# A change to a kernel

A Trainium2 kernel in raw Bass. Each change is traced through the code before it is run; then its result is given, and at the end why.

## The inputs

From the reference program:

~~~python
kernel_name = 'mk_decoder_preln_d2_seqx_r4_70a530'
~~~

The reference program's inputs, by name, type and shape:

~~~text
x: float32 [8, 256, 256]
ctx_1024: float32 [8, 256, 256]
mask_BxS2_ik0: int32 [8, 256]
L0_attn_Wq: float32 [256, 256]
L0_attn_Wk: float32 [256, 256]
L0_attn_Wv: float32 [256, 256]
L0_attn_Wo: float32 [256, 256]
L0_xattn_igate_w: float32 [4, 768]
L0_xattn_igate_b: float32 [4]
L0_xattn_fgate_w: float32 [4, 768]
L0_xattn_fgate_b: float32 [4]
L0_xattn_out_w: float32 [256]
L0_ffn_Wq: float32 [512, 256]
L0_ffn_keys: float32 [4, 128, 2, 64]
L0_ffn_down_embed: float32 [4096, 256]
L0_ffn_up_embed: float32 [4096, 256]
L0_ffn_Wg: float32 [1024, 256]
L0_ffn_Wu: float32 [1024, 256]
L0_ffn_Wd: float32 [256, 1024]
L1_attn_Wk: float32 [256, 256]
L1_attn_Wq: float32 [256, 256]
L1_attn_Wv: float32 [256, 256]
L1_xattn_Wq: float32 [256, 1024]
L1_xattn_Wk: float32 [256, 256]
L1_xattn_Wv: float32 [256, 256]
L1_xattn_Wo: float32 [1024, 256]
L1_ffn_Wqkv: float32 [6, 256, 3072]
L1_ffn_q_scale: float32 [6, 64]
L1_ffn_k_scale: float32 [6, 64]
L1_ffn_Wo: float32 [6, 1024, 256]
L1_ffn_ln_g: float32 [6, 256]
L1_ffn_ln_b: float32 [6, 256]
L1_ffn_W1: float32 [6, 256, 1364]
L1_ffn_b1: float32 [6, 1364]
L1_ffn_W2: float32 [6, 682, 256]
L1_ffn_b2: float32 [6, 256]
~~~

## The kernel

This version passes the check below. Parts that the changes do not touch are left out, as marked.

~~~python
import numpy as np
from contextlib import ExitStack
from dataclasses import dataclass
import concourse.bass as bass
from concourse import mybir
F32 = mybir.dt.float32
BF16 = mybir.dt.bfloat16
I32 = mybir.dt.int32
U32 = mybir.dt.uint32
ALU = mybir.AluOpType
ACT = mybir.ActivationFunctionType
AX = mybir.AxisListType.X
P = 128
BATCH, SEQ, D = 8, 256, 256
TILES = SEQ // P
# ... lines 16 to 25 left out
def first_layers(nc, xall, x_loaded, ident, ident_bf, shared, dram):
    H4, DH = 4, 64
# ... lines 28 to 30 left out
    HALF = TOPK // 2
    HALVES = 2 * GROUPS
    RH = 4
# ... lines 34 to 37 left out
    HP = P // 2
# ... lines 39 to 191 left out
    ACC_ORDER = [piece for piece, n in pieces("tensor") if n == 0 and piece in TO_ACC]
    ctx = ExitStack()
    with ctx:
        def sb(name, shape, dt=F32):
            return ctx.enter_context(nc.sbuf_tensor("f_" + name, shape, dt))
        def sem(name):
            return ctx.enter_context(nc.semaphore("f_" + name))
# ... lines 199 to 216 left out
        pairs = sb("pairs", [P, HP])
# ... lines 218 to 259 left out
        rows = sb("rows", [P, RH, HALF, 2 * D])
# ... lines 261 to 281 left out
        bank = [ctx.enter_context(nc.psum_tensor(f"fp{i}", [P, 512], F32)) for i in range(BANKS)]
# ... lines 283 to 329 left out
        def _(sp):
# ... lines 331 to 334 left out
            def b_ctx(n):
                wait(sp, ps_full, max(Slot(x, n - 1).full for x in ("b_cT", "b_h0", "b_h1")) if n > 0 else 0)
                sp.dma_start(ctx_b[:, :, :], dram["ctx"][n].rearrange("(t p) d -> p t d", p=P)).then_inc(ctx_loaded, 16)
                for t in range(TILES):
                    sp.dma_start(ctx_one[:, t, :, 0:DH], dram["ctx"][n, t * P:(t + 1) * P, :].rearrange("p (h d) -> p h d", h=H4)).then_inc(ctx_loaded, 16)
            def e_ctx(n):
                wait(sp, ps_full, Slot("e_cT", n - 1).full if n > 0 else 0)
                sp.dma_start(ctx_e[:, :, :], dram["ctx"][n].rearrange("(t p) d -> p t d", p=P)).then_inc(ctx_e_loaded, 16)
# ... lines 343 to 462 left out
        def _(pe):
# ... lines 464 to 561 left out
            def b_q(pair):
                def scores(n):
# ... lines 564 to 597 left out
            def c_s(t):
                def scores(n):
# ... lines 600 to 622 left out
            def c_y(half):
                def down(n):
                    first, final = ACC_ORDER[0] == f"c_y{half}", ACC_ORDER[-1] == f"c_y{half}"
# ... lines 626 to 635 left out
            def c_up(j):
                def add_rows(n):
                    first, final = ACC_ORDER[0] == f"c_up{j}", ACC_ORDER[-1] == f"c_up{j}"
# ... lines 639 to 705 left out
            def e_w_(n):
# ... lines 707 to 712 left out
                both = pooled[:, :, :].rearrange("p k n -> p (k n)")
# ... lines 714 to 787 left out
        def _(act):
            F = nc.scalar.activation
            chain = Chain(act, act_step)
            def copy_of(name, dst, readers, width=512, parts=P):
                def copy(n):
                    s = Slot(name, n)
                    act.wait_ge(ps_full, s.full)
                    wait(act, ps_full, last_before(name, n, readers))
                    F(dst, s.bank[0:parts, 0:width], ACT.Copy).then_inc(s.taken, 1)
# ... lines 797 to 928 left out
        def _(dve):
            V = nc.vector
            chain = Chain(dve, dve_step)
            def copy_of(name, dst, readers, width=512, parts=P):
                def copy(n):
                    s = Slot(name, n)
                    dve.wait_ge(ps_full, s.full)
                    wait(dve, ps_full, last_before(name, n, readers))
                    V.tensor_copy(dst, s.bank[0:parts, 0:width]).then_inc(s.taken, 1)
                return copy
            def stats_of(s):
                def x_written(n):
                    if s == "a":
                        dve.wait_ge(x_loaded[n], 16)
                    elif s in "bde":
                        slot = Slot({"b": "a_y", "d": "c_fold", "e": "d_o"}[s], n)
                        dve.wait_ge(slot.taken, slot.after)
                    else:
                        dve.wait_ge(b_added, n + 1)
                def measure(n):
# ... lines 949 to 956 left out
                    V.tensor_scalar(var_eps[:, :], mv[:, :, 1], 1e-5, None, ALU.add).then_inc(stats[s], 1)
# ... lines 958 to 965 left out
            def add_tiles(name):
                def add(n):
                    s = Slot(name, n)
                    dve.wait_ge(ps_full, s.full)
                    x = xall[:, n, :, :]
                    V.tensor_tensor(x, s.bank[:, :].rearrange("p (t d) -> p t d", t=TILES), x, ALU.add).then_inc(s.taken, 1)
                return add
            def a_z(n):
# ... lines 974 to 978 left out
                V.scalar_tensor_tensor(flat(a_p[:, :, :]), s.bank[:, 0:SEQ], 0.25, flat(block_mask[:, :, :]), ALU.mult, ALU.add).then_inc(s.taken, 1)
# ... lines 980 to 986 left out
            def b_g(n):
# ... lines 988 to 991 left out
                V.tensor_scalar(g_in[:, :], s.bank[0:H4, 0:SEQ], gate_b[0:H4, :], None, ALU.add)
                V.tensor_scalar(g_raw[32:36, :], s.bank[32:36, 0:SEQ], gate_b[32:36, :], None, ALU.add).then_inc(gates_raw, 1)
                dve.wait_ge(gates_raw, n + 1)
                dve.sem_inc(s.taken, 1)
            def b_scan(n):
# ... lines 997 to 999 left out
                chain.link(V.tensor_tensor_scan(g_e[:, :], g_f[:, :], zeros[:, :], 0.0, ALU.add, ALU.add))
                chain.link(V.tensor_tensor(g_in[:, 1:SEQ], g_in[:, 1:SEQ], g_e[:, 0:SEQ - 1], ALU.subtract))
                chain.link(V.tensor_tensor_scan(g_top[:, :], g_in[:, :], zeros[:, :], -BIG, ALU.max, ALU.add))
                V.tensor_tensor(g_f[:, :], g_e[:, :], g_top[:, :], ALU.add).then_inc(gates_top, 1)
# ... lines 1004 to 1013 left out
            def b_h(t):
                def invert(n):
# ... lines 1016 to 1018 left out
                    sums = s.bank[:, 0:H4 * (DH + 1)].rearrange("p (h d) -> p h d", h=H4)[:, :, DH]
                    th = slice(t * H4, (t + 1) * H4)
# ... lines 1021 to 1024 left out
                    chain.link(V.tensor_scalar(inv[:, th], norm[:, th], 1e-8, None, ALU.add))
                    V.reciprocal(inv[:, th], inv[:, th]).then_inc(b_inverted, 1)
                return invert
            def b_centre(n):
                dve.wait_ge(b_summed, TILES * (n + 1))
                wait(dve, b_shifted, n)
                V.tensor_scalar(b_mean[:, :], b_sum[:, :], -1.0 / DH, None, ALU.mult).then_inc(b_meant, 1)
            def b_spread(n):
                dve.wait_ge(b_squared, n + 1)
                V.tensor_scalar(b_var[:, :], b_squares[:, :], 1.0 / DH, 1e-5, ALU.mult, ALU.add).then_inc(b_spread_, 1)
# ... lines 1035 to 1038 left out
            def b_add(n):
# ... lines 1040 to 1043 left out
                V.tensor_tensor(x, by_tile, x, ALU.add).then_inc(b_added, 1)
# ... lines 1045 to 1057 left out
            def c_pair(n):
# ... lines 1059 to 1062 left out
                chain.link(V.tensor_tensor(pair[:, :, :, :], best[:, 0].rearrange("p g (i a) -> p g i a", a=1).broadcast_to([P, GROUPS, TOPK, TOPK]),
                                           best[:, 1].rearrange("p g (a j) -> p g a j", a=1).broadcast_to([P, GROUPS, TOPK, TOPK]), ALU.add))
# ... lines 1065 to 1070 left out
            def pick_of(xy):
# ... lines 1072 to 1076 left out
                chain.link(V.tensor_reduce(picked[:, xy, :], pick[:, :, :], AX, ALU.add))
# ... lines 1078 to 1082 left out
            def c_pick1(n):
                pick_of(1)
                chain.link(V.scalar_tensor_tensor(expertf[:, :], picked[:, 0, :], float(NK), picked[:, 1, :], ALU.mult, ALU.add))
# ... lines 1086 to 1090 left out
            def c_weight(n):
                dve.wait_ge(sm_exped, n + 1)
                chain.link(V.tensor_reduce(sm_sum[:, :], sm_e[:, :, :], AX, ALU.add))
                chain.link(V.reciprocal(sm_inv[:, :], sm_sum[:, :]))
                chain.link(V.scalar_tensor_tensor(weight[:, n % 2, :, :], sm_e[:, :, :], 0.5, sm_inv[:, :].rearrange("p (g a) -> p g a", a=1).broadcast_to([P, GROUPS, TOPK]), ALU.mult, ALU.mult))
            def c_dot(j):
                def dot(n):
# ... lines 1098 to 1100 left out
                    for k in range(HALF):
                        last = V.tensor_tensor_reduce(rows[:, j % RH, k, 0:D], hc[:, n % 2, j // (HALVES // TILES), :], rows[:, j % RH, k, 0:D], 1.0, 0.0,
                                                      ALU.mult, ALU.add, dots[:, j % 2, k:k + 1])
                    last.then_inc(dotted, 1)
                return dot
            def c_coef(j):
                g, r = j // 2, slice(j % 2 * HALF, (j % 2 + 1) * HALF)
                def coefficients(n):
# ... lines 1109 to 1111 left out
                    chain.link(V.scalar_tensor_tensor(coef[:, b, :], tanhs[:, b, :], 1.0, dots[:, b, :], ALU.add, ALU.mult))
# ... lines 1113 to 1115 left out
            def c_m(i):
                def gate(n):
                    s = Slot(f"c_m{i}", n)
                    dve.wait_ge(m_tanhed, MC * n + i + 1)
                    chain.link(V.scalar_tensor_tensor(mT[:, i, :], mT[:, i, :], 1.0, s.bank[:, 0:SEQ], ALU.add, ALU.mult))
# ... lines 1121 to 1133 left out
            def d_o(n):
                s = Slot("d_o", n)
                dve.wait_ge(ps_full, s.full)
                for t in range(TILES):
                    x = xall[:, n, t, :]
                    last = V.scalar_tensor_tensor(x, s.bank[:, t * D:(t + 1) * D], d_inv[:, t:t + 1], x, ALU.mult, ALU.add)
                last.then_inc(s.taken, 1)
            def e_hT(n):
# ... lines 1142 to 1144 left out
                V.tensor_reduce(flat(pooled[:, 0:KC, :]), s.bank[:, :].rearrange("p (kb j) -> p kb j", j=BLK), AX, ALU.add).then_inc(e_pooled, 1)
# ... lines 1146 to 1162 left out
            def e_low(n):
                chain.link(V.tensor_tensor(e_p[:, :, :], e_p[:, :, :], each(shut, 2), ALU.add))
# ... lines 1165 to 1172 left out
            def f_stats(n):
# ... lines 1174 to 1183 left out
                V.tensor_scalar(shared.var_eps[:, n, :], shared.mv[:, n, :, 1], 1e-5, None, ALU.add).then_inc(measured, 1)
# ... lines 1185 to 1197 left out
            for piece, n in pieces("vector"):
                if piece == "b_add" and not gained:
                    dve.wait_ge(loaded["b"], 16 * LOADS["b"])
                    V.tensor_scalar(out_gain[:, :], out_gain[:, :], 1.0, None, ALU.add).then_inc(gain_set, 1)
# ... lines 1202 to 1206 left out
def local_layers(nc, xall, ident, ident_bf, passed, shared, dram, layers, out_dram):
    H, DH = 16, 64
    INNER = H * DH
    HP = H // 2
    FF = FF_WIDTH
    FC = (FF + P - 1) // P
    FULL = FC - 1
    FR = FF - FULL * P
    TAIL = 2 * FULL * P
# ... lines 1216 to 1224 stand in the diff
    ORDER = {}
    ORDER["tensor"] = [
        ("project", 4, 0), ("project", 5, 0), ("wo", 0, -2), ("qk_turn", 1, 0), ("project", 6, 0), ("project", 8, 0),
        ("project", 7, 0), ("project", 9, 0), ("scores", 3, -1), ("w1", 1, -3), ("qk_turn", 2, 0), ("qk_turn", 3, 0),
        ("values", 0, -1), ("w1", 2, -3), ("qk_turn", 4, 0), ("project", 10, 0), ("qk_turn", 5, 0), ("xs", 0, 1), ("project", 11, 0),
        ("scores", 0, 0), ("w1", 3, -3), ("w1", 4, -3), ("w1", 5, -3), ("values", 1, -1),
        ("project", 0, 1), ("project", 1, 1), ("scores", 1, 0), ("project", 2, 1), ("values", 2, -1),
        ("w2", 0, -3), ("qk_turn", 7, 0), ("w2", 1, -3), ("project", 3, 1), ("qk_turn", 6, 0), ("xn", 0, -2), ("values", 3, -1),
        ("w1", 0, -2), ("scores", 2, 0), ("qk_turn", 0, 1),
    ]
    ORDER["scalar"] = [
        ("o_copy", 3, -2), ("project", 4, 0), ("project", 5, 0), ("project", 6, 0), ("project", 8, 0), ("qk_turn", 1, 0),
        ("project", 7, 0), ("project", 9, 0), ("exp", (2, 0), -1), ("w1", 1, -3), ("exp", (2, 1), -1), ("exp", (3, 0), -1), ("qk_turn", 3, 0),
        ("w1", 2, -3), ("project", 10, 0), ("qk_turn", 5, 0), ("exp", (3, 1), -1), ("project", 11, 0), ("o_copy", 0, -1), ("w1", 3, -3), ("xs", 0, 1),
        ("w1", 4, -3), ("w1", 5, -3), ("gelu", 0, -3), ("project", 0, 1), ("o_copy", 1, -1), ("project", 1, 1),
        ("exp", (0, 0), 0), ("o_copy", 2, -1), ("project", 2, 1), ("qk_turn", 7, 0), ("exp", (0, 1), 0), ("xn", 0, -2),
        ("project", 3, 1), ("w1", 0, -2), ("exp", (1, 0), 0), ("exp", (1, 1), 0),
    ]
    ORDER["vector"] = [
        ("rotate", 3, 0), ("qk_turn", 0, 0), ("top", (2, 1), -1), ("rotate", 4, 0), ("rotate", 5, 0), ("norm", 1, -1), ("turn", 1, -1),
        ("rotate", 6, 0), ("rotate", 7, 0), ("top", (3, 0), -1), ("w1", 1, -3), ("res_a", 0, -2), ("qk_turn", 2, 0),
        ("top", (3, 1), -1), ("qk_turn", 4, 0), ("w1", 2, -3), ("norm", 2, -1), ("turn", 2, -1), ("norm", 3, -1), ("turn", 3, -1), ("w1", 3, -3), ("w1", 4, -3), ("ln_stats", 0, -2),
        ("w1", 5, -3), ("top", (0, 0), 0), ("ln_apply", 0, -2), ("top", (0, 1), 0), ("gates", 0, -3), ("rotate", 0, 1),
        ("rotate", 1, 1), ("rotate", 2, 1), ("res_f", 0, -3), ("norm", 0, 0), ("turn", 0, 0), ("qk_turn", 6, 0), ("top", (1, 0), 0),
        ("top", (1, 1), 0), ("w1", 0, -2), ("top", (2, 0), 0), ("entry", 0, 2),
# ... lines 1250 to 1259 left out
    START["vector"] = [
        ("rotate", 3, 0), ("qk_turn", 0, 0), ("top", (2, 1), -1), ("rotate", 4, 0), ("rotate", 5, 0), ("norm", 1, -1), ("turn", 1, -1),
        ("rotate", 6, 0), ("qk_turn", 2, 0), ("rotate", 7, 0), ("top", (3, 0), -1), ("w1", 1, -3), ("res_a", 0, -2),
        ("top", (3, 1), -1), ("qk_turn", 4, 0), ("w1", 2, -3), ("norm", 2, -1), ("turn", 2, -1), ("norm", 3, -1), ("turn", 3, -1), ("w1", 3, -3), ("w1", 4, -3), ("ln_stats", 0, -2),
        ("w1", 5, -3), ("top", (0, 0), 0), ("ln_apply", 0, -2), ("top", (0, 1), 0), ("gates", 0, -3), ("rotate", 0, 1),
        ("rotate", 1, 1), ("rotate", 2, 1), ("res_f", 0, -3), ("norm", 0, 0), ("turn", 0, 0), ("qk_turn", 6, 0), ("top", (1, 0), 0),
        ("top", (1, 1), 0), ("w1", 0, -2), ("top", (2, 0), 0), ("entry", 0, 2),
    ]
    END = {}
    END["tensor"] = [
        ("wo", 0, -2), ("w1", 1, -3), ("w1", 2, -3), ("w1", 3, -3), ("w1", 4, -3), ("w1", 5, -3), ("xn", 0, -2), ("w1", 0, -2), ("w1", 1, -2),
        ("w2", 0, -3), ("w2", 1, -3), ("w1", 2, -2), ("w1", 3, -2), ("w2_last", 0, -2), ("w2_last", 1, -2), ("w1", 4, -2), ("w2_last", 2, -2),
        ("w1", 5, -2), ("w2_last", 3, -2), ("w2_last", 4, -2), ("w2_last", 5, -2),
    ]
    END["scalar"] = [
        ("o_copy", 3, -2), ("w1", 1, -3), ("w1", 2, -3), ("w1", 3, -3), ("w1", 4, -3), ("w1", 5, -3), ("gelu", 0, -3), ("xn", 0, -2),
        ("w1", 0, -2), ("w1", 1, -2), ("w1", 2, -2), ("w1", 3, -2), ("w1", 4, -2), ("w1", 5, -2),
    ]
    END["vector"] = [
        ("res_a", 0, -2), ("w1", 1, -3), ("w1", 2, -3), ("w1", 3, -3), ("ln_stats", 0, -2), ("w1", 4, -3), ("w1", 5, -3), ("ln_apply", 0, -2),
        ("gates", 0, -3), ("w1", 0, -2), ("w1", 1, -2), ("res_f", 0, -3), ("w1", 2, -2), ("w1", 3, -2), ("w1", 4, -2), ("w1", 5, -2), ("res_f", 0, -2),
# ... lines 1281 to 1283 left out
    AHEADS = [ahead for order in ORDER.values() for _, _, ahead in order]
    FIRST, LAST = max(AHEADS), -min(AHEADS)
    def pieces(engine):
        for step in range(-FIRST, STEPS + 1):
            for what, k, ahead in START.get(engine, ORDER[engine]) if step == 0 else ORDER[engine]:
                if 0 <= step + ahead < STEPS:
                    yield what, k, step + ahead
        for what, k, ahead in END[engine]:
            yield what, k, STEPS + 1 + ahead
    TURNED = [event for event in pieces("tensor") if event[0] in ("xs", "qk_turn", "xn")]
    PROJECTED = [event for event in pieces("tensor") if event[0] in ("project", "w1")]
    TP_COUNT = {event: c for c, event in enumerate(TURNED)}
    PJ_COUNT = {event: c for c, event in enumerate(PROJECTED)}
    ctx = ExitStack()
    with ctx:
        def sb(name, shape, dt=F32):
            return ctx.enter_context(nc.sbuf_tensor("l_" + name, shape, dt))
        def sem(name):
            return ctx.enter_context(nc.semaphore("l_" + name))
# ... lines 1303 to 1308 left out
        qk_gain = sb("qk_gain", [P, 2, 2, DH])
        rope_base = sb("rope_0", [P, 2, 2, TILES, DH])
        rope = sb("rope", [P, 2, 2, TILES, DH])
# ... lines 1312 to 1315 left out
        qk_sq = sb("qk_sq", [P, 2, 512])
        qk_cos = sb("qk_cos", [P, 2, 512])
        qk_sin = sb("qk_sin", [P, 2, 512])
        qk_rot = sb("qk_rot", [P, ROTS, 512])
        ss = sb("ss", [P, 2, 8])
        ssm = sb("ssm", [P, 2, 8])
        r_q = sb("r_q", [P, 2, TILES, H])
        r_k = sb("r_k", [P, 2, 8])
        minus_half = sb("minus_half", [P, 8])
# ... lines 1325 to 1331 stand in the diff
        probs = sb("probs", [P, 2, UH, TILES * P])
        p_turned = sb("p_turned", [P, 2, 4, TILES, UH, BLOCK])
        pT = sb("pT", [P, 2, 4, TILES, UH, BLOCK])
        oT = sb("oT", [P, HP, SEQ])
        xf = sb("xf", [P, TILES, D])
        xn = sb("xn", [P, TILES, D])
        xnT = sb("xnT", [P, KC, SEQ])
        bn = sb("bn", [P, TILES, 6])
        mv = sb("mv", [P, TILES, 2])
        var_eps = sb("var_eps", [P, TILES])
# ... lines 1342 to 1351 stand in the diff
        w1_loaded, cols_loaded, w2_loaded = sem("w1_loaded"), sem("cols_loaded"), sem("w2_loaded")
        xf_staged = sem("xf_staged")
# ... lines 1354 to 1360 stand in the diff
        rotated = sem("rotated")
        turned_32, moved, cleared = sem("turned_32"), [sem(f"moved{u}") for u in range(UNITS)], sem("cleared")
        sc_full, topped, exped, summed_up, normed = sem("sc_full"), sem("topped"), sem("exped"), sem("summed_up"), sem("normed")
        o_full, o_taken = sem("o_full"), sem("o_taken")
        wo_done, w2_done = sem("wo_done"), sem("w2_done")
        res_a, res_f = sem("res_a"), sem("res_f")
        stats_ready, rstd_ready, xn_ready = sem("stats_ready"), sem("rstd_ready"), sem("xn_ready")
        gated, gelus, h_ready = sem("gated"), sem("gelus"), sem("h_ready")
        dve_ln, pool_front, pool_init = sem("dve_ln"), sem("pool_front"), sem("pool_init")
        entry_done = sem("entry_done")
# ... lines 1371 to 1381 stand in the diff
            return max(tp_slot(n, what, k)[2] for k in ks) if n >= 0 else 0
        def projected(n, what, ks):
            return max(pj_slot(n, what, k)[2] for k in ks) if n >= 0 else 0
        FINAL = STEPS - 1
        hT_last = probs[:, :, :, :].rearrange("p a h k -> p (a h k)")[:, 0:FC * SEQ].rearrange("p (f q) -> p f q", f=FC)
        gate_last = pT[:, :, :, :, :, :].rearrange("p a b t h q -> p (a b t h q)")[:, 0:FC * SEQ].rearrange("p (f q) -> p f q", f=FC)
        y_last = sc[0][:, :].rearrange("p (t d) -> p t d", t=TILES)
        def mlp_buffers(n):
            return (hT_last, gate_last) if n == FINAL else (hT, gate)
        BY_ACT = lambda i: i % 2 == 1
        block = ctx.enter_context(nc.Block())
        def program(engine, do):
            for what, k, n in pieces(engine):
                do[what](n, n % 2, k)
        @block.sync
        def _(sp):
            def load_gain(l):
                sp.dma_start(qk_gain[:, :, :, :].rearrange("p a b d -> p (a b d)"),
                             dram["gains"][l, :].rearrange("(a n) -> a n", a=1).broadcast_to([P, 4 * DH])).then_inc(gain_loaded, 16)
# ... lines 1401 to 1418 left out
            def next_qk(n, par, _):
                l = next_layer(n)
                if l:
                    sp.wait_ge(pj_full, projected(n, "project", range(len(QK))))
# ... lines 1423 to 1426 left out
            def next_v(n, par, _):
                l = next_layer(n)
                if l:
                    sp.wait_ge(pj_full, projected(n, "project", range(len(PROJ))))
# ... lines 1431 to 1437 left out
            def this_1(n, par, _):
                l = n // BATCH
                if n % BATCH == 2 and l > 0:
                    sp.wait_ge(pj_full, projected(BATCH * l - 1, "w1", range(FC)))
# ... lines 1442 to 1450 left out
                l = n // BATCH
                if n % BATCH == 2 and l > 0:
                    sp.wait_ge(w2_done, BATCH * l)
                    apart(sp, passed)
                    load_2(l)
            def move(n, par, u):
                sp.wait_ge(turned_32, UNITS * n + u + 1)
                apart(sp, passed)
# ... lines 1459 to 1466 stand in the diff
                sp.dma_start(out_dram[row].rearrange("(t p) d -> p t d", p=P), xall[:, row, :, :]).then_inc(stored, 16)
            sp.dma_start(rope_base[:, :, :, :, :].rearrange("p a b t d -> p (a b t d)"), dram["rope_base"]).then_inc(const_loaded, 16)
            load_gain(0)
            sp.wait_ge(consts_set, 3)
            load_1(0)
            load_cols(0)
            load_2(0)
            program("sync", {"load_o": this_o, "load_qk": next_qk, "load_v": next_v, "load_1": this_1, "load_cols": this_cols, "load_2": this_2,
# ... lines 1475 to 1483 left out
        def _(pool):
# ... lines 1485 to 1514 left out
            def rope_tables(n, par, _):
                pool.wait_ge(gain_loaded, 16 * (n // BATCH + 1))
                wait(pool, qk_read, 8 * n)
                for s in range(2):
                    last = pool.tensor_tensor(rope[:, s, :, :, :], rope_base[:, s, :, :, :],
                                              qk_gain[:, s, :, :].rearrange("p b (a d) -> p b a d", a=1).broadcast_to([P, 2, TILES, DH]), ALU.mult)
                last.then_inc(rope_ready, 1)
                if n == 0:
                    shut_keys()
                    last_entry_rstd()
                    pool.memset(pT[:, :, :, :, :, :], 0.0).then_inc(cleared, 1)
# ... lines 1526 to 1534 left out
            def rotate(n, par, i):
# ... lines 1536 to 1543 left out
                wait(pool, tp_full, turned(n, "qk_turn", [i - ROTS]) if i >= ROTS else turned(n - 1, "qk_turn", [i + len(QK) - ROTS]))
                pool.tensor_tensor(qk_rot[:, i % ROTS, :], qk_cos[:, b, :], qk_sin[:, b, :], ALU.add).then_inc(rotated if s == 0 else pool_front, 1)
# ... lines 1546 to 1554 left out
                pool.tensor_tensor(heads, heads, r_k[:, b, :].rearrange("p (h a) -> p h a", a=1).broadcast_to([P, 8, DH]),
                                   ALU.mult).then_inc(rotated, 1)
            start(pool)
            program("gpsimd", {"ln_rstd": ln_rstd, "rope": rope_tables, "rotate": rotate, "ones": ones})
        @block.tensor
        def _(pe):
            def turn_in(event):
                wait(pe, tp_taken[event[0]], event[1])
                return tp[event[0]]
            def copied(taken, slot_of, n, what, ks):
                last = {}
                for k in sorted(ks, key=lambda k: slot_of(n, what, k)[2]):
                    b, before, _ = slot_of(n, what, k)
# ... lines 1568 to 1570 left out
            def blocks(block_of, event):
# ... lines 1572 to 1575 left out
                last.then_inc(tp_full, 1)
            def x_turn(n, par, _):
# ... lines 1578 to 1582 left out
                blocks(lambda t, k: stream[:, n % BATCH, t, k * P:(k + 1) * P], tp_slot(n, "xs"))
            def project(n, par, j):
                t, s, c = PROJ[j]
                b, before, _ = pj_slot(n, "project", j)
                if j == 0 or j == len(QK):
                    copied(tp_taken, tp_slot, n, "xs", [0])
# ... lines 1589 to 1592 left out
                wait(pe, pj_taken[b], before)
                for k in range(KC):
                    last = pe.matmul(pj[b][:, :], xT[:, k, t * P:(t + 1) * P], w_qkv[:, k, s * INNER + c * 512:s * INNER + (c + 1) * 512],
                                     start=(k == 0), stop=(k == KC - 1))
                last.then_inc(pj_full, 1)
            def qk_turn(n, par, i):
                pe.wait_ge(rotated, 8 * n + i + 1)
                bank = turn_in(tp_slot(n, "qk_turn", i))
                for m in range(4):
                    last = pe.transpose(bank[:, m * P:(m + 1) * P], qk_rot[:, i % ROTS, m * P:(m + 1) * P], ident[:, :])
                last.then_inc(tp_full, 1)
            def scores(n, par, u):
                if u % 2 == 0:
                    copied(tp_taken, tp_slot, n, "qk_turn", [4 * (u // 2) + i for i in range(4)])
                wait(pe, topped, 8 * n + 2 * u)
                apart(pe, passed)
                halves = (slice(0, DH), slice(DH, P))
                for p in range(2):
                    at = p * SEQ
                    for window in range(4):
                        q = slice(window * DH, (window + 1) * DH)
                        out = slice(at + (window // 2) * P, at + (window // 2 + 1) * P)
                        for bank, rows in zip(sc, halves):
                            keys = kT[rows, 2 * u + p, 0:P] if window < 2 else kT[rows, 2 * u + p, P:SEQ]
                            if window == 2:
                                keys = kT[rows, 2 * u + p, DH:DH + P].rearrange("p (a j) -> p a j", a=2)[:, ::-1, :]
                            last = pe.matmul(bank[halves[window % 2], out], qT[rows, 2 * u + p, q], keys, start=True, stop=True)
                            if p == 1 and window == 3:
                                last.then_inc(sc_full, 1)
            def values(n, par, u):
                pe.wait_ge(moved[u], MOVED * (n + 1))
                if u == 0:
# ... lines 1625 to 1637 stand in the diff
                pe.wait_ge(wo_loaded, 16 * (n // BATCH + 1))
                wait(pe, res_f, n - 1)
                for t in range(TILES):
                    for k in range(HP):
                        last = pe.matmul(y_ps[:, t, :], oT[:, k, t * P:(t + 1) * P], w_o[:, k, :], start=(t == 0 and k == 0),
                                         stop=(t == TILES - 1 and k == HP - 1))
                last.then_inc(wo_done, 1)
            def xn_turn(n, par, _):
                pe.wait_ge(xn_ready, n + 1)
                blocks(lambda t, k: xn[:, t, k * P:(k + 1) * P], tp_slot(n, "xn"))
            def w1(n, par, f):
                if f == 0:
                    pe.wait_ge(w1_loaded, 16 * (n // BATCH + 1))
                    copied(tp_taken, tp_slot, n, "xn", [0])
                b, before, _ = pj_slot(n, "w1", f)
                wait(pe, pj_taken[b], before)
                for s in range(2 if f < FULL else 1):
                    at = s * FULL * P + f * P if f < FULL else TAIL
                    for k in range(KC):
                        last = pe.matmul(pj[b][:, s * SEQ:(s + 1) * SEQ], w_1[:, k, at:at + P], xnT[:, k, :], start=(k == 0), stop=(k == KC - 1))
                last.then_inc(pj_full, 1)
            def w2(n, par, t):
# ... lines 1660 to 1664 left out
                    last = pe.matmul(y_ps[:, t, :], hT[:, f, t * P:(t + 1) * P], w_2[:, f, :], start=(f == 0), stop=(f == FC - 1))
                if t == TILES - 1:
                    last.then_inc(w2_done, 1)
            def w2_last(n, par, f):
                b, before, _ = pj_slot(n, "w1", f)
                pe.wait_ge(pj_taken[b], before + 1)
                for t in range(TILES):
                    last = pe.matmul(y_last[:, t, :], hT_last[:, f, t * P:(t + 1) * P], w_2[:, f, :], start=(f == 0 and t == 0),
                                     stop=(f == FC - 1 and t == TILES - 1))
                if f == FC - 1:
                    last.then_inc(w2_done, 1)
            pe.wait_ge(consts_set, 4)
            program("tensor", {"xs": x_turn, "project": project, "qk_turn": qk_turn, "scores": scores, "values": values,
                         "wo": wo, "xn": xn_turn, "w1": w1, "w2": w2, "w2_last": w2_last})
        def copy_turned(eng, copy, n, i):
            t, s, c = QK[i]
            b, _, full = tp_slot(n, "qk_turn", i)
            eng.wait_ge(tp_full, full)
            copy((kT if s else qT)[:, 4 * c:4 * c + 4, t * P:(t + 1) * P], tp[b][:, :].rearrange("p (m q) -> p m q", m=4)).then_inc(tp_taken[b], 1)
        @block.scalar
        def _(act):
            def copy(dst, src):
                return nc.scalar.activation(dst, src, ACT.Copy)
            def x_turn(n, par, _):
                b, _, full = tp_slot(n, "xs")
                act.wait_ge(tp_full, full)
                wait(act, pj_full, projected(n - 1, "project", range(len(PROJ))))
                copy(xT[:, 0, :], tp[b][:, 0:SEQ])
                copy(xT[:, 1, 1:SEQ], tp[b][:, SEQ:2 * SEQ - 1]).then_inc(tp_taken[b], 1)
            def project(n, par, j):
                t, s, c = PROJ[j]
# ... lines 1696 to 1705 stand in the diff
                copy(qk_raw[:, i % 2, :], pj[b][:, :])
                nc.scalar.activation(qk_sq[:, i % 2, :], pj[b][:, :], ACT.Square).then_inc(pj_taken[b], 1)
            def qk_turn(n, par, i):
                if BY_ACT(i):
                    copy_turned(act, copy, n, i)
            def exps(n, par, k):
                u, p = k
                act.wait_ge(topped, 8 * n + 2 * u + p + 1)
                for x in range(2):
                    for t in range(TILES):
                        at = 2 * p + x
                        tile = probs[:, u % 2, at, t * P:(t + 1) * P]
                        last = nc.scalar.activation(tile, tile, ACT.Exp, bias=low[:, u % 2, at, t:t + 1], scale=-1.0, accum_out=p_sum[:, u % 2, at, t:t + 1])
                last.then_inc(exped, 1)
# ... lines 1720 to 1726 stand in the diff
                act.wait_ge(cols_loaded, 16 * (n // BATCH + 1))
                for k in range(KC):
                    last = nc.scalar.activation(xnT[:, k, :], tp[b][:, k * SEQ:(k + 1) * SEQ], ACT.Identity, bias=ln_b[:, k:k + 1], scale=ln_g[:, k:k + 1])
                last.then_inc(tp_taken[b], 1)
            def w1(n, par, f):
                b, _, full = pj_slot(n, "w1", f)
                act.wait_ge(pj_full, full)
                if f == 0 and n < FINAL:
                    wait(act, h_ready, n)
                func = ACT.Gelu if n == FINAL else ACT.Identity
                into = mlp_buffers(n)[1]
                if f < FULL:
                    nc.scalar.activation(into[:, f, :], pj[b][:, SEQ:2 * SEQ], func, bias=b1[:, 1, f:f + 1]).then_inc(gated, 1)
                else:
                    rows = slice(DH, DH + FR)
                    nc.scalar.activation(into[slice(0, FR) if n == FINAL else rows, f, :], pj[b][rows, 0:SEQ], func,
                                         bias=b1[rows, 1, f:f + 1]).then_inc(gated, 1)
            def gelu(n, par, _):
                act.wait_ge(gated, FC * (n + 1))
                nc.scalar.activation(gate[:, 0:FULL, :], gate[:, 0:FULL, :], ACT.Gelu)
                nc.scalar.activation(gate[0:FR, FULL, :], gate[DH:DH + FR, FULL, :], ACT.Gelu).then_inc(gelus, 1)
            act.wait_ge(consts_set, 4)
            program("scalar", {"xs": x_turn, "project": project, "qk_turn": qk_turn, "exp": exps, "o_copy": o_copy,
                          "xn": xn_turn, "w1": w1, "gelu": gelu})
# ... lines 1751 to 1753 left out
        def _(dve):
            def copy(dst, src):
                return nc.vector.tensor_copy(dst, src)
            def start(dve):
# ... lines 1758 to 1768 left out
                nc.vector.tensor_scalar(shared.var_eps[:, last, :], shared.mv[:, last, :, 1], 1e-5, None, ALU.add).then_inc(entry_measured, 1)
# ... lines 1770 to 1779 left out
            def ln_stats(n, par, _):
# ... lines 1781 to 1791 left out
                nc.vector.tensor_scalar(var_eps[:, :], mv[:, :, 1], 1e-5, None, ALU.add).then_inc(stats_ready, 1)
            def ln_apply(n, par, _):
                dve.wait_ge(rstd_ready, n + 1)
                wait(dve, tp_full, turned(n - 1, "xn", [0]))
                for t in range(TILES):
                    last = nc.vector.tensor_scalar(xn[:, t, :], xf[:, t, :], mv[:, t, 0:1], rstd[:, t:t + 1], ALU.subtract, ALU.mult)
                last.then_inc(xn_ready, 1)
            def rotate(n, par, i):
# ... lines 1800 to 1802 left out
                b, before, _ = pj_slot(n, "project", i)
                dve.wait_ge(pj_taken[b], before + 1)
# ... lines 1805 to 1807 left out
                squares = nc.vector.tensor_reduce(ss[:, i % 2, :], qk_sq[:, i % 2, :].rearrange("p (h d) -> p h d", h=8), AX, ALU.add)
                if n == 0:
                    squares.then_inc(first_squares, 1)
                def table(r, lo, hi):
                    return rope[:, s, r, t, lo:hi].rearrange("p (a d) -> p a d", a=1).broadcast_to([P, 8, hi - lo])
                nc.vector.tensor_tensor(cos, raw, table(0, 0, DH), ALU.mult)
                hd = DH // 2
                nc.vector.tensor_tensor(sin[:, :, 0:hd], raw[:, :, hd:DH], table(1, 0, hd), ALU.mult)
                nc.vector.tensor_tensor(sin[:, :, hd:DH], raw[:, :, 0:hd], table(1, hd, DH), ALU.mult).then_inc(qk_read, 1)
                if n == 0:
                    first_sum(i)
            def first_sum(i):
# ... lines 1820 to 1823 left out
                wait(dve, tp_full, turned(0, "qk_turn", [i - ROTS]) if i >= ROTS else 0)
                nc.vector.tensor_tensor(whole, qk_cos[:, b, :], qk_sin[:, b, :], ALU.add).then_inc(first_sums if s else rotated, 1)
                if s == 1:
# ... lines 1827 to 1829 left out
                    nc.vector.tensor_tensor(heads, heads, r_k[:, b, :].rearrange("p (h a) -> p h a", a=1).broadcast_to([P, 8, DH]), ALU.mult).then_inc(rotated, 1)
            def qk_turn(n, par, i):
                if not BY_ACT(i):
                    copy_turned(dve, copy, n, i)
            def tops(n, par, k):
                u, p = k
                if p == 0:
                    dve.wait_ge(sc_full, 2 * (UNITS * n + u + 1))
# ... lines 1838 to 1840 left out
                    wait(dve, turned_32, UNITS * n + u - 1)
                    apart(dve, passed)
                for x in range(2):
                    for t in range(TILES):
                        at, h = 2 * p + x, UH * u + 2 * p + x
                        cols = slice(p * SEQ + t * P, p * SEQ + (t + 1) * P)
                        last = nc.vector.tensor_tensor_reduce(probs[:, u % 2, at, t * P:(t + 1) * P], sc[x][:, cols], shut[:, t, :],
                                                              r_q[:, par, t, h:h + 1], 3.0e38, ALU.add, ALU.min, low[:, u % 2, at, t:t + 1])
                last.then_inc(topped, 1)
            def norm(n, par, u):
                dve.wait_ge(exped, 8 * n + 2 * u + 2)
                wait(dve, normed, UNITS * n + u)
                nc.vector.reciprocal(p_inv[:, :], p_sum[:, u % 2, :, :].rearrange("p h t -> p (h t)")).then_inc(summed_up, 1)
                dve.wait_ge(summed_up, UNITS * n + u + 1)
                tiles = probs[:, u % 2, :, :].rearrange("p h k -> p (h k)").rearrange("p (a k) -> p a k", k=P)
                nc.vector.tensor_tensor(tiles, tiles, p_inv[:, :].rearrange("p (a k) -> p a k", k=1).broadcast_to([P, UH * TILES, P]), ALU.mult).then_inc(normed, 1)
            def turn(n, par, u):
                dve.wait_ge(normed, UNITS * n + u + 1)
# ... lines 1859 to 1865 left out
            def add_attn(n, par, _):
                dve.wait_ge(wo_done, n + 1)
                row = n % BATCH
                nc.vector.tensor_tensor(stream[:, row, :, :], y_ps[:, :, :], stream[:, row, :, :], ALU.add).then_inc(res_a, 1)
            def halves(n, par, f):
                m = P if f < FULL else FR
                b, _, _ = pj_slot(n, "w1", f)
                dve.wait_ge(gated, FC * n + f + 1)
                if n == FINAL:
                    if f == FULL:
                        dve.wait_ge(last_ones, 1)
                    nc.vector.scalar_tensor_tensor(hT_last[0:m, f, :], pj[b][0:m, 0:SEQ], b1[0:m, 0, f:f + 1], gate_last[0:m, f, :],
                                                   ALU.add, ALU.mult).then_inc(pj_taken[b], 1)
                    return
                nc.vector.tensor_scalar(hT[0:m, f, :], pj[b][0:m, 0:SEQ], b1[0:m, 0, f:f + 1], None, ALU.add).then_inc(pj_taken[b], 1)
            def gates(n, par, _):
                b, before, _ = pj_slot(n, "w1", FC - 1)
                dve.wait_ge(pj_taken[b], before + 1)
                dve.wait_ge(gelus, n + 1)
                for rows, chunks in ((P, slice(0, FULL)), (FR, slice(FULL, FC))):
                    last = nc.vector.tensor_tensor(hT[0:rows, chunks, :], hT[0:rows, chunks, :], gate[0:rows, chunks, :], ALU.mult)
                last.then_inc(h_ready, 1)
            def add_ffn(n, par, _):
                row = n % BATCH
                if n < STEPS - BATCH:
                    dve.wait_ge(w2_done, n + 1)
                    nc.vector.tensor_tensor(stream[:, row, :, :], y_ps[:, :, :], stream[:, row, :, :], ALU.add).then_inc(res_f, 1)
                    return
                dve.wait_ge(res_a, n + 1)
                nc.vector.tensor_tensor(xall[:, row, :, :], xall[:, row, :, :], stream[:, row, :, :], ALU.add).then_inc(summed, 1)
                dve.wait_ge(w2_done, n + 1)
                dve.wait_ge(summed, n - (STEPS - BATCH) + 1)
                if n < FINAL:
                    nc.vector.tensor_tensor(xall[:, row, :, :], y_ps[:, :, :], xall[:, row, :, :], ALU.add).then_inc(res_f, 1)
                    return
                for t in range(TILES):
                    nc.vector.tensor_tensor(xall[:, row, t, :], y_last[:, t, :], xall[:, row, t, :], ALU.add).then_inc(last_added, 1)
            start(dve)
            program("vector", {"ln_stats": ln_stats, "ln_apply": ln_apply, "rotate": rotate, "qk_turn": qk_turn, "top": tops, "norm": norm,
                          "turn": turn, "res_a": add_attn, "w1": halves, "gates": gates, "res_f": add_ffn, "entry": entry})
# ... lines 1906 to 1927 left out
def build(nc, dram, out_dram):
    with ExitStack() as ctx:
        def sb(name, shape, dt=F32):
            return ctx.enter_context(nc.sbuf_tensor(name, shape, dt))
        xall = sb("x_all", [P, BATCH, TILES, D])
        ident, ident_bf = sb("identity", [P, P]), sb("identity_bf", [P, P], BF16)
        x_loaded = [ctx.enter_context(nc.semaphore(f"x_loaded{n}")) for n in range(BATCH)]
        passed = ctx.enter_context(nc.semaphore("passed"))
        identity_step = ctx.enter_context(nc.semaphore("identity_step"))
        inner = dram["L1_ffn_Wo"].shape[1]
        shared = Shared(w_qkv=sb("w_qkv", [P, KC, 3 * inner]), w_o=sb("w_o", [P, inner // P, D]), mv=sb("entry_mv", [P, BATCH, TILES, 2]),
                        var_eps=sb("entry_var_eps", [P, BATCH, TILES]), rstd=sb("entry_rstd", [P, BATCH, TILES]),
                        wqk_loaded=ctx.enter_context(nc.semaphore("wqk_loaded")), wv_loaded=ctx.enter_context(nc.semaphore("wv_loaded")),
                        wo_loaded=ctx.enter_context(nc.semaphore("wo_loaded")), entry_ready=ctx.enter_context(nc.semaphore("entry_ready")), dram=dram)
# ... lines 1942 to 1953 left out
def rotary_base():
# ... lines 1955 to 1965 left out
    both = np.stack([q, k]).reshape(2, 2, TILES, P, dim)
    return np.ascontiguousarray(both.transpose(3, 0, 1, 2, 4).reshape(P, -1), dtype=np.float32)
def lay_out(inp):
    a = {k: np.asarray(v) for k, v in inp.items()}
    c = lambda x: np.ascontiguousarray(x)
    o = {"x": c(a["x"]), "ctx": c(a["ctx_1024"]), "mask": c(a["mask_BxS2_ik0"])}
# ... lines 1972 to 1977 left out
    keys = a["L0_ffn_keys"]
    nk, dh = keys.shape[1], keys.shape[3]
    o["c_keys"] = c(keys.reshape(2, 2, nk, 2, dh).transpose(1, 4, 3, 0, 2).reshape(2 * dh, 4 * nk))
# ... lines 1981 to 1995 left out
    w1 = a[f + "W1"]
    ends = np.zeros((depth, D, P), np.float32)
    ends[:, :, 0:rest], ends[:, :, half:half + rest] = w1[:, :, full:ff], w1[:, :, ff + full:two_ff]
    o["ff_w1"] = c(np.concatenate([w1[:, :, 0:full], w1[:, :, ff:ff + full], ends], 2))
    w2 = np.zeros((depth, full + P, D), np.float32)
    w2[:, 0:ff], w2[:, ff] = a[f + "W2"], a[f + "b2"]
    o["ff_w2"] = c(w2)
# ... lines 2003 to 2005 left out
    cols = [b1.transpose(0, 3, 1, 2).reshape(depth, P, -1)]
    cols += [a[f + g].reshape(depth, KC, P).transpose(0, 2, 1) for g in ("ln_g", "ln_b")]
    o["ff_cols"] = c(np.concatenate(cols, 2))
# ... lines 2009 to 2020 left out
~~~

## The check

Each version is built for the chip and then run in the instruction-level simulator with its race detector on. The run must end, and the outputs must be finite and agree with the reference within bounds. A version can fail by a data race, a semaphore race, a deadlock, NaN or inf, wrong values, a read of memory that it has not written, or a refusal by the build. The simulator fills memory that was never written with NaN and refuses most reads of bytes that still belong to an earlier tile. The race detector takes semaphore waits and drains, with what follows from them, as order. Queue order serves between TensorE's matmuls and transposes, except in the row-tile case below; on another engine it does not order a compute instruction's write after an earlier compute instruction's read, whatever the distance. It also counts as data races, when nothing orders them, two engines on one PSUM bank and 32-partition quadrant, reads included; two matmuls from different row tiles of one tiling mode into one bank and quadrant; and two Pool instructions in which different Q7 cores both read or both write the same 16 partitions, the cores being counted from each operand's start partition. A wait on an engine's compute instruction covers its earlier compute instructions. Most reads of SBUF or PSUM bytes last written under another tensor's name are refused, padding included.

## Change 1, to the kernel above

~~~diff
--- before.py
+++ after.py
@@ -1216,9 +1216,10 @@
     UNITS, UH = 4, 4
     STEPS = layers * BATCH
     ROTS = 4
+    TPS = 1
     BLOCK = 32
-    MOVES = [(a, b, 0) for a, b in ((1, 0), (2, 0), (2, 1), (3, 1), (3, 2), (0, 0), (1, 1), (2, 2), (3, 3))]
-    MOVES += [(a, b, 1) for a, b in ((0, 2), (0, 3), (1, 3))]
+    MOVES = [(a, b, 0, a if b < 2 else a - 2, 0) for a, b in ((1, 0), (2, 0), (2, 1), (3, 1), (3, 2), (0, 0), (1, 1), (2, 2), (3, 3))]
+    MOVES += [(a, b, 1, a + 2, 0) for a, b in ((0, 2), (0, 3), (1, 3))]
     MOVED = 16 * len(MOVES)
     QK = [(t, s, c) for c in range(2) for t in range(TILES) for s in range(2)]
     PROJ = QK + [(t, 2, c) for t in range(TILES) for c in range(2)]
@@ -1325,7 +1326,6 @@
         qT = sb("qT", [P, HP, SEQ])
         kT = sb("kT", [P, HP, SEQ])
         v = sb("v", [P, 2, TILES, INNER])
-        v_mid = sb("v_mid", [P, 2, INNER])
         low = sb("low", [P, 2, UH, TILES])
         p_sum = sb("p_sum", [P, 2, UH, TILES])
         p_inv = sb("p_inv", [P, UH * TILES])
@@ -1342,10 +1342,10 @@
         rstd = sb("rstd", [P, TILES])
         gate = sb("gate", [P, FC, SEQ])
         hT = sb("hT", [P, FC, SEQ])
-        tp = [ctx.enter_context(nc.psum_tensor(f"tp{i}", [P, 512], F32)) for i in range(2)]
+        tp = [ctx.enter_context(nc.psum_tensor(f"tp{i}", [P, 512], F32)) for i in range(TPS)]
         pj = [ctx.enter_context(nc.psum_tensor(f"pj{i}", [P, 512], F32)) for i in range(2)]
         sc = [ctx.enter_context(nc.psum_tensor(f"sc{i}", [P, 512], F32)) for i in range(2)]
-        o_ps = ctx.enter_context(nc.psum_tensor("o_ps", [P, 2, SEQ], F32))
+        o_ps = ctx.enter_context(nc.psum_tensor("o_ps", [P, 2, 512], F32))
         y_ps = ctx.enter_context(nc.psum_tensor("y_ps", [P, TILES, D], F32))
         const_loaded, gain_loaded, consts_set = sem("const_loaded"), sem("gain_loaded"), sem("consts_set")
         wqk_loaded, wv_loaded, wo_loaded = shared.wqk_loaded, shared.wv_loaded, shared.wo_loaded
@@ -1354,7 +1354,7 @@
         shut_set, last_ones, last_added = sem("shut_set"), sem("last_ones"), sem("last_added")
         entry_measured = sem("entry_measured")
         rope_ready = sem("rope_ready")
-        tp_full, tp_taken = sem("tp_full"), [sem("tp_taken0"), sem("tp_taken1")]
+        tp_full, tp_taken = sem("tp_full"), [sem(f"tp_taken{i}") for i in range(TPS)]
         pj_full, pj_taken = sem("pj_full"), [sem("pj_taken0"), sem("pj_taken1")]
         qk_read = sem("qk_read")
         first_squares, first_sums = sem("first_squares"), sem("first_sums")
@@ -1371,11 +1371,11 @@
         dve_entry = sem("dve_entry")
         summed = sem("summed")
         stored = sem("stored")
-        def slot(table, n, what, k):
+        def slot(table, n, what, k, banks=2):
             c = table[what, k, n]
-            return c % 2, c // 2, c + 1
+            return c % banks, c // banks, c + 1
         def tp_slot(n, what, k=0):
-            return slot(TP_COUNT, n, what, k)
+            return slot(TP_COUNT, n, what, k, TPS)
         def pj_slot(n, what, k):
             return slot(PJ_COUNT, n, what, k)
         def turned(n, what, ks):
@@ -1459,8 +1459,8 @@
                 if n == 0 and u < 2:
                     sp.wait_ge(cleared, 1)
                 wait(sp, o_full, UNITS * n + u - 1)
-                for a, b, t in MOVES:
-                    sp.dma_start(pT[b * BLOCK:(b + 1) * BLOCK, u % 2, a, t:TILES, :, :],
+                for a, b, t, slot, into in MOVES:
+                    sp.dma_start(pT[b * BLOCK:(b + 1) * BLOCK, u % 2, slot, into:into + TILES - t, :, :],
                                  p_turned[a * BLOCK:(a + 1) * BLOCK, u % 2, b, t:TILES, :, :]).then_inc(moved[u], 16)
             def store(row):
                 sp.wait_ge(res_f, STEPS - BATCH + row + 1)
@@ -1625,13 +1625,15 @@
                     copied(pj_taken, pj_slot, n, "project", range(len(QK), len(PROJ)))
                 wait(pe, o_taken, UNITS * n + u)
                 apart(pe, passed)
-                for p in range(2):
-                    for keys, t, a, b in ((v[:, par, 0, :], 0, 0, 4), (v_mid[:, par, :], 1, 0, 2), (v[:, par, 1, :], 1, 2, 4)):
-                        q = slice(t * P + a * BLOCK, t * P + b * BLOCK)
-                        for x in range(2):
-                            h = UH * u + 2 * p + x
-                            last = pe.matmul(o_ps[x * DH:(x + 1) * DH, p, q], keys[:, h * DH:(h + 1) * DH], pT[:, u % 2, a:b, t, 2 * p + x, :],
-                                             start=True, stop=True)
+                begun = set()
+                for p, b in ((0, 0), (1, 1), (1, 0), (0, 1), (0, 2), (1, 3), (1, 2), (0, 3)):
+                    rows = slice(b % 2 * DH, (b % 2 + 1) * DH)
+                    q = slice(b * DH, min((b + 2) * DH, SEQ))
+                    for x in range(2):
+                        h = UH * u + 2 * p + x
+                        last = pe.matmul(o_ps[x * DH:(x + 1) * DH, p, q], v[rows, par, b // 2, h * DH:(h + 1) * DH], pT[rows, u % 2, 0:4 if b < 3 else 2, b // 2, 2 * p + x, :],
+                                         start=(p not in begun), stop=(b == 3 if p == 0 else b == 2))
+                    begun.add(p)
                 last.then_inc(o_full, 1)
             def wo(n, par, _):
                 pe.wait_ge(o_taken, UNITS * (n + 1))
@@ -1696,10 +1698,7 @@
                 b, _, full = pj_slot(n, "project", j)
                 act.wait_ge(pj_full, full)
                 if s == 2:
-                    cols = slice(c * 512, (c + 1) * 512)
-                    mid = slice(0, DH) if t == 1 else slice(DH, P)
-                    copy(v[:, par, t, cols], pj[b][:, :])
-                    copy(v_mid[mid, par, cols], pj[b][mid, :]).then_inc(pj_taken[b], 1)
+                    copy(v[:, par, t, c * 512:(c + 1) * 512], pj[b][:, :]).then_inc(pj_taken[b], 1)
                     return
                 i = QK.index(PROJ[j])
                 wait(act, qk_read, 8 * n + i - 1)
@@ -1720,7 +1719,7 @@
             def o_copy(n, par, u):
                 act.wait_ge(o_full, UNITS * n + u + 1)
                 wait(act, wo_done, n)
-                copy(oT[:, 2 * u:2 * u + 2, :].rearrange("p k q -> p (k q)"), o_ps[:, :, :].rearrange("p k q -> p (k q)")).then_inc(o_taken, 1)
+                copy(oT[:, 2 * u:2 * u + 2, :], o_ps[:, :, 0:SEQ]).then_inc(o_taken, 1)
             def xn_turn(n, par, _):
                 b, _, full = tp_slot(n, "xn")
                 act.wait_ge(tp_full, full)
~~~

### Trace

**1. The diff, in order.**
- `TPS = 1` is added. `MOVES` entries gain a `slot` and an `into`.
- SBUF `v_mid` is removed.
- `tp` goes from two PSUM banks to one. `o_ps` goes from `[P, 2, SEQ]` to `[P, 2, 512]`.
- `tp_taken` becomes a list of one semaphore. `slot` takes `banks`, and `tp_slot` passes `TPS`.
- The `move` DMAs write `pT[.., slot, into:into + TILES - t]`.
- `values` becomes eight pairs `(p, b)` times two `x`. Each contracts 64 rows and accumulates into `o_ps`.
- ACT's `project` writes `v` only. `o_copy` reads `o_ps[:, :, 0:SEQ]`.

**2. PSUM space.** Each `[P, 512]` F32 tensor is one 2 KiB bank. Now tp 1, pj 2, sc 2, `o_ps` 2 and `y_ps` 1 make 8, as 2+2+2+1+1 did. In `o_ps`, p = 0 and p = 1 each own one bank. No matmul output exceeds 128 columns. The space fits.

**3. MOVES shapes and positions.** (1,0,0) has slot 1 and into 0: destination t 0:2, source t 0:2, equal. (0,2,1) has slot 2 and into 0: destination t 0:1, source t 1:2, both one wide. Do two moves hit one place?
- Partition block 0 takes slots 1, 2, 0.
- Block 1 takes slots 2, 3, 1.
- Block 2 takes (3,2)→1, (2,2)→0, (0,2)→2.
- Block 3 takes (3,3)→1, (0,3)→2, (1,3)→3.

All are distinct. There are still 12 moves, so `MOVED` is 192, and the wait `MOVED * (n + 1)` matches 16 per move.

**4. Do the new matmuls pair the right keys and queries?**
- b=0: keys 0..63, rows 0:64, t 0, slots 0..3 are queries 0..127. `q` is 0:128.
- b=1: keys 64..127, rows 64:128, t 0. Slots 0,1 are query blocks 2,3 of tile 0 and slots 2,3 are blocks 0,1 of tile 1, so queries 64..191. `q` is 64:192. For tile 1's first window `scores` places keys 64..127 in columns 64..127 through `[:, ::-1, :]`, so source blocks 2 and 3 are those keys.
- b=2: keys 128..191, t 1, queries 128..255. `q` is 128:256.
- b=3: rows 64:128, t 1, slots 0:2, two times 32 columns. `q` is 192:256, 64 columns.

Places no move writes, such as block 0 slot 3, keep the zeros of `pool.memset(pT...)`, since every unit rewrites the same positions. The first two moves also wait for `cleared`. The mapping is arithmetically right.

**5. Accumulation flags.** p=0 runs b = 0, 1, 2, 3: start at b 0, stop at b 3. p=1 runs b = 1, 0, 3, 2: start at b 1, stop at b 2. `begun.add(p)` comes after both x, so each x clears its own two quadrants (x=0 partitions 0..63, x=1 partitions 64..127). The first p=1 matmul covers columns 64:192. The next covers 0:128, overwriting 0:64 where bits are clear and adding on 64:128. Columns 192:256 are first met by b 3, then b 2 adds. All 256 columns that `o_copy` reads are written, and the bank's upper half is not read. The values come out right if the writes are ordered.

**6. Are they ordered?** The array row tile follows the operands' start partition. `rows = slice(b % 2 * DH, ...)` gives row tile 0 for even b and row tile 64 for odd b, with K = 64 and M = 64, one tiling mode. The issue list, as bank/row tile:
- (0,0): bank 0, row 0
- (1,1): bank 1, row 64
- (1,0): bank 1, row 0
- (0,1): bank 0, row 64
- (0,2): bank 0, row 0
- (1,3): bank 1, row 64
- (1,2): bank 1, row 0
- (0,3): bank 0, row 64

At x=0, (1,1) writes bank 1, partitions 0..63, columns 64:192 from row tile 64. Two matmuls later (1,0) at x=0 writes bank 1, partitions 0..63, columns 0:128 from row tile 0. Both bank and quadrants agree, and columns 64..127 are even the same words.

**7. Does a line close it?** The waits in `values` are `moved[u]`, the `copied` wait, `o_taken` and `apart`, all before the loop. Inside the loop there is no wait, and the only increment is `last.then_inc(o_full, 1)` at the end. The alternation pairs (0,0) with (1,1) in different banks, and (1,0) with (0,1) likewise. Queue order puts (1,0) behind (0,0) in row tile 0, but nothing puts it behind (1,1) in row tile 64. The Trainium skill's PSUM page says different row tiles may not access one bank at the same time, that software must synchronise them, and that doing so raises the collision error or gives silently wrong sums. The check likewise withholds queue order across row tiles. The pairs (0,0)/(0,1) and (1,0)/(1,3) have the same fault. `scores` avoids it: `zip(sc, halves)` gives each row tile its own bank. The old `values` used K = 128, one row tile. This suspicion stays open and is the finding.

**8. One tp bank: deadlock?** With `banks` = 1, event c waits for `tp_taken[0]` >= c, so each turn waits for the preceding copy. Steady step:
- qk_turn 1 needs DVE's qk_turn 0, second in its order.
- qk_turn 2 needs ACT's qk_turn 1, which follows project 8; tensor issues that earlier.
- qk_turn 3 needs DVE's qk_turn 2, behind top (3,0), w1 1 and res_a; tensor has issued scores 3, w1 1 and wo.
- qk_turn 4 needs ACT's qk_turn 3, behind exp (3,0).
- qk_turn 5 needs DVE's 4, behind top (3,1).
- xs needs ACT's 5, behind project 10, already issued.
- qk_turn 7 needs ACT's xs, behind project 11, o_copy 0 and w1 3, all issued before.
- qk_turn 6 needs ACT's 7, behind o_copy 2, whose values 2 is earlier.
- xn needs DVE's 6, behind norm 0, whose exp (0,1) precedes ACT's xn.
- The next qk_turn 0 needs ACT's xn.

END has only xn turns. No cycle appears. The increments from ACT and DVE alternate under these waits, so `tp_taken` has no ambiguous wait.

**9. Remaining places.** `v_mid` has no reader left in the printed code. ACT's single copy of `v` still increments `pj_taken[b]` after its read. `o_copy` reads two banks after `o_full` with shapes `[P, 2, 256]` on both sides. `values` waits for `o_taken` before rewriting them. The body of `apart` is not printed, but it is called only before the loop.

**10. Weighing.** Layout, sums, counts and the one-bank ring hold. The unordered row tiles in one `o_ps` bank and quadrant occur at the first `values` call, on every schedule, since no semaphore stands between them. The forecast is a data race between (1,1) and (1,0), or their bank 0 counterparts.

Verdict before the run: it fails with a data race (chance of passing: 7 in 100).

### Result

The version failed with a data race.

~~~text
PsumBankConflict: PSUM bank conflict (core 0): PE WRITE(o_ps) and the earlier PE WRITE(o_ps) both use PSUM bank 6, partitions 0-31, and nothing orders them: the earlier instruction is PE instruction #3392 and engine PE is only synchronized with PE instructions through #3385. PSUM collision: two Tensor Engine matmuls from different row tiles (stationary operands at SBUF partitions 64 and 0, tiling mode 64x64) write the same PSUM bank quadrant (partitions 0-63 and 0-63) without ordering. The PE array runs different row tiles of one tiling mode concurrently; on trn2 this is NRT error 1004 (PSUM_COLLISION) at 4 or more fp32 columns per matmul and silently wrong sums at 1-2 columns.
Prior Instruction I-20321 :  PE Matmult out=[dt.float32@o_ps_set+576:[[1024, 64], [1, 128]]] in=[dt.float32@l_pT_set+131136:[[2048, 64], [256, 4], [1, 32]], dt.float32@l_v_set+262272:[[4096, 64], [1, 64]]] start_tensor_calc=True stop_tensor_calc=False tile_size=(64, 64) tile_position=(64, 0) 
Current Instruction I-20323 :  PE Matmult out=[dt.float32@o_ps_set+512:[[1024, 64], [1, 128]]] in=[dt.float32@l_pT_set+64:[[2048, 64], [256, 4], [1, 32]], dt.float32@l_v_set+128:[[4096, 64], [1, 64]]] start_tensor_calc=False stop_tensor_calc=False tile_size=(64, 64) tile_position=(0, 0) 
~~~

## Trying a fix

Steps 6 and 7 found it. I-20321 at `o_ps` +576, row tile 64, is (1,1) at x=0; I-20323 at +512, row tile 0, is (1,0). PE is synchronized only through #3385, before #3392. Completion waits or explicit drains must separate every row-tile change in both banks; three per call suffice.

~~~diff
--- before.py
+++ after.py
@@ -1362,5 +1362,5 @@
         turned_32, moved, cleared = sem("turned_32"), [sem(f"moved{u}") for u in range(UNITS)], sem("cleared")
         sc_full, topped, exped, summed_up, normed = sem("sc_full"), sem("topped"), sem("exped"), sem("summed_up"), sem("normed")
-        o_full, o_taken = sem("o_full"), sem("o_taken")
+        o_full, o_taken, o_part = sem("o_full"), sem("o_taken"), sem("o_part")
         wo_done, w2_done = sem("wo_done"), sem("w2_done")
         res_a, res_f = sem("res_a"), sem("res_f")
@@ -1627,5 +1627,7 @@
                 apart(pe, passed)
                 begun = set()
-                for p, b in ((0, 0), (1, 1), (1, 0), (0, 1), (0, 2), (1, 3), (1, 2), (0, 3)):
+                for at, (p, b) in enumerate(((0, 0), (1, 1), (1, 0), (0, 1), (0, 2), (1, 3), (1, 2), (0, 3))):
+                    if at in (2, 4, 6):
+                        pe.wait_ge(o_part, 3 * (UNITS * n + u) + at // 2)
                     rows = slice(b % 2 * DH, (b % 2 + 1) * DH)
                     q = slice(b * DH, min((b + 2) * DH, SEQ))
@@ -1635,4 +1637,6 @@
                                          start=(p not in begun), stop=(b == 3 if p == 0 else b == 2))
                     begun.add(p)
+                    if at in (1, 3, 5):
+                        last.then_inc(o_part, 1)
                 last.then_inc(o_full, 1)
             def wo(n, par, _):
~~~

Each wait covers all earlier matmuls, so each pair of entries starts with both banks settled, and within a pair the banks differ. Every call adds three to `o_part`, and the wait thresholds run through the same three values, each increment following the previous wait. The new semaphore replaces the one the change dropped. A fault hidden behind the first, in the one-bank `tp` ring or left-out lines, is the remaining risk; a pass is likely. Chance of passing: 87 in 100.

The patched version stopped with an error in the simulator.

~~~text
RuntimeError: I-20324: start=False matmul into o_ps accumulates into some of its elements and overwrites others (their has_written bits differ): an earlier matmul of the group wrote a different footprint
~~~

### A second try, on top of the first

The race message is gone; a fault it hid now shows. I-20324 is, with the added wait shifting the number by one, likely (1,0) at x=0. (1,1) started bank p=1 with columns 64:192, so (1,0) over 0:128 finds 0:64 clear and 64:128 set. The change's p=1 order sets this off, which step 5 accepted; (0,1) and (0,2) straddle likewise in bank p=0. Each matmul needs a uniform footprint. Order 0, 2, 1, 3 supplies it for both p: 0:128 and 128:256 overwrite clear bits, then 64:192 and 192:256 add on set ones. The stop moves to b 3. One completion wait per bank before its first row-64 matmul then keeps row tiles apart: at (0,1) and (1,1).

~~~diff
--- before.py
+++ after.py
@@ -1627,7 +1627,7 @@
                 apart(pe, passed)
                 begun = set()
-                for at, (p, b) in enumerate(((0, 0), (1, 1), (1, 0), (0, 1), (0, 2), (1, 3), (1, 2), (0, 3))):
-                    if at in (2, 4, 6):
-                        pe.wait_ge(o_part, 3 * (UNITS * n + u) + at // 2)
+                for at, (p, b) in enumerate(((0, 0), (0, 2), (1, 0), (0, 1), (1, 2), (0, 3), (1, 1), (1, 3))):
+                    if at in (3, 6):
+                        pe.wait_ge(o_part, 2 * (UNITS * n + u) + at // 3)
                     rows = slice(b % 2 * DH, (b % 2 + 1) * DH)
                     q = slice(b * DH, min((b + 2) * DH, SEQ))
@@ -1635,7 +1635,7 @@
                         h = UH * u + 2 * p + x
                         last = pe.matmul(o_ps[x * DH:(x + 1) * DH, p, q], v[rows, par, b // 2, h * DH:(h + 1) * DH], pT[rows, u % 2, 0:4 if b < 3 else 2, b // 2, 2 * p + x, :],
-                                         start=(p not in begun), stop=(b == 3 if p == 0 else b == 2))
+                                         start=(p not in begun), stop=(b == 3))
                     begun.add(p)
-                    if at in (1, 3, 5):
+                    if at in (1, 4):
                         last.then_inc(o_part, 1)
                 last.then_inc(o_full, 1)
~~~

Every later matmul now meets bits that are all clear or all set, as `wo` already does in one bank with a single start. The wait at (0,1) covers (0,0) and (0,2); the wait at (1,1) covers (1,0) and (1,2). Increments after positions 1 and 4 match two per call, each ordered after the previous wait. A remaining fault in the one-bank `tp` ring or left-out lines could still show; a pass is likely. Chance of passing: 88 in 100.

The patched version passed the check.

The run confirms both repairs together: neither the row-tile conflict nor the mixed written-bits remain in the check (not run on a chip). The patch cures the fault with two waits per call and keeps the change whole. It gives up row-tile overlap at both ends: (0,0) and (0,2) share a row tile, as do (1,1) and (1,3). "Each matmul needs a uniform footprint" is the simulator's demand; the chip decides element by element.

## Why change 1 failed

The first deciding rule is in the message and on the Trainium skill's PSUM page: different row tiles of one tiling mode may not write one bank and quadrant unordered, and software must separate them. Before the change K = 128 filled a single row tile, so queue order served. A chip would be harmed by the failing form: the page reports error 1004 at 4 or more fp32 columns, and these matmuls write 128. This kernel on a chip is not run.

The second rule is the simulator's, for matmuls issued as these are: a `start=False` matmul has to find its elements' written-bits all set or all clear.

The trace in hindsight. The forecast was right, and for the true cause; steps 6 and 7 decided it.

Step 5 worked out that the p=1 matmul after the first overwrites some columns and adds on others. It took that as sound, and by the PSUM rules the sums would be right once ordered, but the simulator refuses such a matmul. The race hid this until the first try.

Step 8 is false where it says "The increments from ACT and DVE alternate": the copies of qk_turn 5, xs and qk_turn 7 are three ACT increments in a row. The chain still holds, because each turn waits for the preceding copy.

Step 2's "No matmul output exceeds 128 columns" holds for `o_ps` but not for every bank: `project` writes 512 columns, which is one whole bank.

Step 9 leaves the body of `apart` unread, and its placement before the loop is printed. The result settles that nothing there orders the pair. The patched version keeps the single `tp` bank and the `MOVES` layout and passes, which bears out in the simulator the positions of step 3 and step 8's finding of no deadlock.

To carry over. When a change splits one contraction into matmuls whose stationary operands start at different partitions, list bank, quadrant, row tile and columns per matmul. Look for a completion wait or an explicit drain wherever the row tile changes within one tiling mode on one bank and quadrant, and, for the simulator, check that each accumulating matmul meets written-bits that are all set or all clear.
